# A change to a kernel

A Trainium2 kernel in raw Bass. Each change is traced through the code before it is run; then its result is given, and at the end why.

## The inputs

From the reference program:

~~~python
kernel_name = 'mk_decoder_preln_d2_seqx_r8_a07fb5'
~~~

The reference program's inputs, by name, type and shape:

~~~text
x: float32 [1, 1024, 128]
ctx_768: float32 [1, 6404, 96]
L0_attn_w_q: float32 [128, 128]
L0_attn_w_k: float32 [128, 128]
L0_attn_w_v: float32 [128, 128]
L0_attn_w_o: float32 [128, 128]
L0_xattn_wq: float32 [128, 128]
L0_xattn_bq: float32 [128]
L0_xattn_wk: float32 [96, 128]
L0_xattn_bk: float32 [128]
L0_xattn_wv: float32 [96, 128]
L0_xattn_bv: float32 [128]
L0_xattn_wo: float32 [128, 128]
L0_xattn_bo: float32 [128]
L0_ffn_rw1: float32 [128, 512]
L0_ffn_rb1: float32 [512]
L0_ffn_rw2: float32 [512, 8]
L0_ffn_rb2: float32 [8]
L0_ffn_W1: float32 [8, 128, 512]
L0_ffn_b1: float32 [8, 512]
L0_ffn_W2: float32 [8, 512, 128]
L0_ffn_b2: float32 [8, 128]
L1_attn_Wq: float32 [128, 128]
L1_attn_bq: float32 [128]
L1_attn_Wdown: float32 [128, 32]
L1_attn_bdown: float32 [32]
L1_attn_Wup: float32 [32, 256]
L1_attn_bup: float32 [256]
L1_attn_Wout: float32 [128, 128]
L1_attn_bout: float32 [128]
L1_xattn_w_q: float32 [128, 1024]
L1_xattn_w_kv: float32 [96, 2048]
L1_xattn_w_out: float32 [1024, 128]
L1_xattn_b_out: float32 [128]
L1_ffn_Wg: float32 [128, 8]
L1_ffn_bg: float32 [8]
L1_ffn_W1: float32 [8, 128, 512]
L1_ffn_W2: float32 [8, 512, 128]
L1_ffn_W3: float32 [8, 128, 512]
~~~

## The kernel

This version passes the check below. Parts that the changes do not touch are left out, as marked.

~~~python
from contextlib import ExitStack
import numpy as np
import concourse.bass as bass
from concourse import mybir
from concourse.alu_op_type import AluOpType as ALU
F32, BF16, F32R = mybir.dt.float32, mybir.dt.bfloat16, mybir.dt.float32r
ACT = mybir.ActivationFunctionType
AX = mybir.AxisListType.X
P = 128
T, D = 1024, 128
TT = T // P
HALF = 512
HALVES = T // HALF
HEADS, DH = 16, D // 16
NCTX, DC = 6404, 96
KT = -(-NCTX // P)
NPAD = KT * P
LAST_ROWS = NCTX - (KT - 1) * P
EPS = 1e-5
MASKED = -1e30
GROUP = 4
GROUPS = HEADS // GROUP
PARTS = 3
ONE_ROW = PARTS * 32
DH2 = 64
FF, FC, EXPERTS = 512, 4, 8
LATENT = 32
class Mem:
    def __init__(self, nc, stack, prefix):
        self.nc, self.stack, self.prefix, self.sems = nc, stack, prefix, []
        stack.callback(self.zero_semaphores)
    def zero_semaphores(self):
        if self.sems:
            self.nc.clear_and_free_semaphores(self.sems)
            self.nc.all_engine_barrier()
    def sb(self, name, shape, dtype=F32):
        return self.stack.enter_context(self.nc.sbuf_tensor(f"{self.prefix}_{name}", shape, dtype))
    def sem(self, name):
        self.sems.append(self.nc.alloc_semaphore(name=f"{self.prefix}_{name}"))
        return self.sems[-1]
def chained(engine, sem):
    count = [0]
    def step(instruction):
        count[0] += 1
        instruction.then_inc(sem, 1)
        engine.wait_ge(sem, count[0])
    return step
def flat(t):
    return t.rearrange("p a b -> p (a b)")
def layernorm(nc, name, x, xn, xnT, ident, PS):
    with ExitStack() as stack:
# ... lines 52 to 62 left out
        def _(dve):
            step = chained(dve, chain)
            step(dve.tensor_reduce(stat[:, :], x[:, :, :], AX, ALU.add))
            step(dve.tensor_scalar(stat[:, :], stat[:, :], 1.0 / D, None, ALU.mult))
            step(dve.tensor_tensor(xn[:, :, :], x[:, :, :], stat[:, :].unsqueeze(2).to_broadcast([P, TT, D]),
                                   ALU.subtract))
# ... lines 69 to 77 left out
        def _(pool):
            pool.memset(power[:, :], -0.5).then_inc(power_set, 1)
            pool.wait_ge(power_set, 1)
            pool.wait_ge(var_ready, 1)
            pool.tensor_tensor(rstd[:, :], var[:, :], power[:, :], ALU.pow).then_inc(rstd_ready, 1)
        @block.tensor
        def _(pe):
            pe.wait_ge(xn_ready, 1)
            for t in range(TT):
                i = pe.transpose(PS[:, t // 4, (t % 4) * P:(t % 4 + 1) * P], xn[:, t, :], ident[:, :])
                if t % 4 == 3:
                    i.then_inc(turned, 1)
        @block.scalar
        def _(act):
            act.wait_ge(turned, 2)
            act.activation(xnT[:, HALF:T], PS[:, 1, :], ACT.Copy).then_inc(copied, 1)
def project_small_heads(nc, name, m, PS, keysT, krows, nkeys, wk, wv, qsrcT, wq, bq, kparts, qparts, Vall):
# ... lines 95 to 97 left out
    with ExitStack() as stack:
# ... lines 99 to 109 left out
        def _(pe):
            for n, (kind, c, w) in enumerate(fills):
                if n >= 2:
                    pe.wait_ge(biased_ok, n - 1)
# ... lines 114 to 118 left out
            for t in range(ntiles):
                b = t // 4
                if t % 4 == 0 and b >= 4:
                    pe.wait_ge(v_copied, b - 3)
                i = pe.matmul(PS[:, 4 + b % 4, (t % 4) * P:(t % 4 + 1) * P], keysT[0:krows, t * P:(t + 1) * P], wv,
# ... lines 124 to 127 left out
        def _(act):
            for n, (kind, c, w) in enumerate(fills):
                act.wait_ge(filled, n + 1)
                if n >= 2:
                    act.wait_ge(part3, n - 1)
                    act.wait_ge(out[n % 2], 16 * PARTS * (n // 2))
                act.activation(biased[:, n % 2, 0:w], PS[:, n % 2, 0:w], ACT.Identity,
                               bias=bq if kind == "q" and bq is not None else 0.0).then_inc(biased_ok, 1)
                act.wait_ge(biased_ok, n + 1)
                act.activation(parts[:, n % 2, 0, 0:w], biased[:, n % 2, 0:w], ACT.Copy).then_inc(part1, 1)
                act.wait_ge(rest1, n + 1)
                act.activation(parts[:, n % 2, 1, 0:w], rest[:, n % 2, 0:w], ACT.Copy).then_inc(part2, 1)
        @block.vector
        def _(dve):
            for n, (kind, c, w) in enumerate(fills):
                dve.wait_ge(part1, n + 1)
                dve.tensor_tensor(rest[:, n % 2, 0:w], biased[:, n % 2, 0:w], parts[:, n % 2, 0, 0:w],
# ... lines 145 to 155 left out
        def _(pool):
            pool.memset(Vall[:, 0:ntiles, :, DH:DH + 1], 1.0).then_inc(ones_set, 1)
            if nkeys % P:
                pool.wait_ge(ones_set, 1)
                pool.memset(Vall[:, ntiles - 1, :, DH:DH + 1], 0.0).then_inc(ones_set, 1)
                pool.wait_ge(ones_set, 2)
                pool.memset(Vall[0:nkeys % P, ntiles - 1, :, DH:DH + 1], 1.0).then_inc(ones_set, 1)
        @block.sync
        def _(sp):
            for n, (kind, c, w) in enumerate(fills):
                sp.wait_ge(part3, n + 1)
                dst = qparts if kind == "q" else kparts
                for j in range(PARTS):
                    sp.dma_start(dst[j, :, c:c + w], parts[:, n % 2, j, 0:w]).then_inc(out[n % 2], 16)
            for b in range(2):
                sp.wait_ge(out[b], 16 * PARTS * ((len(fills) - b + 1) // 2))
def attend_small_heads(nc, name, PS, ident, identb, ones_col, nkeys, kparts, qparts, Vall, O, causal=None):
# ... lines 173 to 175 left out
    WIDE = 4 * HALF
    max_chunks = []
    for j in range(GROUP):
        for qt in range(TT):
            n = P * (qt + 1) if causal else nkeys
            for piece, c in enumerate(range(0, n, WIDE)):
                max_chunks.append((j, qt, c, min(WIDE, n - c), piece))
    pieces = 1 + max(c[4] for c in max_chunks)
    NMAX, NEXP = len(max_chunks), GROUP * ntiles
    def halves(kt):
        return [hf for hf in range(HALVES) if not causal or kt * P < (hf + 1) * HALF]
    last_tile = [max(kt for kt in range(ntiles) if hf in halves(kt)) for hf in range(HALVES)]
    LOADS = 2 * PARTS * PARTS
    PSf = PS[:, :, :].rearrange("p a b -> p (a b)")
    with ExitStack() as stack:
# ... lines 191 to 206 left out
        ZEROS = 5
        @block.gpsimd
        def _(pool):
            pool.memset(Kst[:, :, :], 0.0).then_inc(zeroed, 1)
            pool.memset(Qst[:, :, :], 0.0).then_inc(zeroed, 1)
            pool.memset(Vst[:, :, :, :], 0.0).then_inc(zeroed, 1)
            pool.memset(prob[:, :, :], 0.0).then_inc(zeroed, 1)
            pool.wait_ge(zeroed, 4)
            pool.memset(Kst[ONE_ROW:ONE_ROW + 1, :, 0:nkeys], 1.0).then_inc(zeroed, 1)
            pool.wait_ge(zeroed, ZEROS)
            with pool.Fori(0, GROUPS) as g:
                pool.tensor_copy(Vst[:, :, :, 0:DH + 1],
                                 Vall[:, 0:ntiles, bass.ds(g * GROUP, GROUP), :]).then_inc(staged, 1)
                pool.wait_ge(pv_done, (g + 1) * ntiles)
        @block.sync
        def _(sp):
            sp.wait_ge(zeroed, ZEROS)
            def load(rows):
                for j in range(PARTS):
                    for i in range(PARTS):
                        r = 32 * j + 8 * i
                        for part, stack_, src in ((j, Kst, kparts), (i, Qst, qparts)):
                            w = npad if stack_ is Kst else T
                            sp.dma_start(stack_[r:r + DH, :, 0:w], src[part, rows, 0:w].rearrange(
                                "(h d) n -> d h n", d=DH)).then_inc(loaded, 16)
# ... lines 232 to 236 left out
        def _(pe):
            pe.wait_ge(zeroed, ZEROS)
            with pe.Fori(0, GROUPS) as g:
                pe.wait_ge(loaded, (g + 1) * (16 * LOADS))
                for c, (j, qt, k0, w, _) in enumerate(max_chunks):
                    if c >= 2:
                        pe.wait_ge(max_reduced, g * NMAX + (c - 1))
                    for k in range(k0, k0 + w, HALF):
                        n = min(HALF, k0 + w - k)
                        at = (c % 2) * WIDE + k - k0
                        diagonal = causal and k + n == P * (qt + 1)
                        i = pe.matmul(PSf[:, at:at + n], Qst[:, j, qt * P:(qt + 1) * P], Kst[:, j, k:k + n],
                                      start=True, stop=True)
# ... lines 250 to 262 left out
                def weigh(kt):
                    pe.wait_ge(exped, g * NEXP + GROUP * (kt + 1))
                    for hf in halves(kt):
                        for j in range(GROUP):
                            i = pe.matmul(PS[32 * j:32 * j + 32, 6 + hf, :], Vst[:, kt, j, :],
                                          prob[:, (kt % 2) * GROUP + j, hf * HALF:(hf + 1) * HALF],
                                          start=(kt == 0), stop=(kt == last_tile[hf]), tile_position=(0, 32 * j))
                    i.then_inc(pv_done, 1)
                for kt in range(ntiles):
                    for j in range(GROUP):
# ... lines 273 to 275 left out
                        for hf in halves(kt):
                            first = kt * P - hf * HALF
                            diagonal = bool(causal) and first >= 0
                            i = pe.matmul(PS[:, 2 * (n % 3) + hf, :], Kst[:, j, kt * P:(kt + 1) * P],
                                          Qst[:, j, hf * HALF:(hf + 1) * HALF], start=True, stop=not diagonal)
# ... lines 281 to 295 left out
        def _(act):
            act.wait_ge(zeroed, ZEROS)
            with act.Fori(0, GROUPS) as g:
# ... lines 299 to 302 left out
                for kt in range(ntiles):
                    for j in range(GROUP):
                        n = kt * GROUP + j
                        act.wait_ge(scored, g * NEXP + (n + 1))
                        if j == 0 and kt >= 2:
                            act.wait_ge(pv_done, g * ntiles + (kt - 1))
                        h0 = halves(kt)[0]
# ... lines 310 to 316 left out
        def _(dve):
            with dve.Fori(0, GROUPS) as g:
                for c, (j, qt, k0, w, piece) in enumerate(max_chunks):
                    dve.wait_ge(max_scored, g * NMAX + (c + 1))
                    at = (c % 2) * WIDE
# ... lines 322 to 325 left out
                for j in (2, 3):
                    dve.wait_ge(top_turned, g * GROUP + (j + 1))
                    dve.tensor_scalar(Qst[ONE_ROW:ONE_ROW + 1, j, :], PSf[ONE_ROW:ONE_ROW + 1, j * T:(j + 1) * T],
                                      -1.0, None, ALU.mult).then_inc(top_negated, 1)
                dve.wait_ge(out_turned, g + 1)
                turned = PSf[:, 0:T].rearrange("p (t j c) -> p t j c", t=TT, j=GROUP)
# ... lines 332 to 337 left out
def attend_context_heads(nc, name, PS, ident, kparts, qparts, Vall, O):
    scale = 1.0 / float(np.sqrt(DH))
    WIDE = 4 * HALF
    CHUNK = 4
    NCH = -(-KT // CHUNK)
    NEXP = GROUP * KT
    first_items = [(j, qt, k0, min(WIDE, NCTX - k0), k0 // WIDE)
                   for j in range(GROUP) for qt in range(TT) for k0 in range(0, NCTX, WIDE)]
    FIRST_PIECES = -(-NCTX // WIDE)
    items = [(c, j, qt) for c in range(NCH) for j in range(GROUP) for qt in range(TT)]
    NMAX, NFIRST = len(items), len(first_items)
    BEHIND = 5
    PER_STEP = 8
    ORDER = ("max", 0, "max", "max", 1, "max", "half 0", "max", 2, "max", "half 1", "max", 3, "max")
    plan, taken = [], 0
    for kt in range(KT):
        n = 0
        while n < PER_STEP and items[taken][0] * CHUNK + BEHIND <= kt:
            n, taken = n + 1, taken + 1
        plan.append(items[taken - n:taken])
    left = items[taken:]
    def width(c):
        return min(CHUNK * P, NCTX - c * CHUNK * P)
    def loads_of(c, n):
        return n * ((NCH + 1 - c % 2) // 2) + (c // 2 + 1)
    PSf = PS[:, :, :].rearrange("p a b -> p (a b)")
    with ExitStack() as stack:
# ... lines 365 to 383 left out
        ZEROS = 5
        @block.gpsimd
        def _(pool):
            pool.memset(Kst[:, :, :], 0.0).then_inc(zeroed, 1)
            pool.memset(Qnext[:, :, :], 0.0).then_inc(zeroed, 1)
            pool.memset(Vst[:, :, :, :], 0.0).then_inc(zeroed, 1)
            pool.wait_ge(zeroed, 4)
            pool.memset(Kst[ONE_ROW:ONE_ROW + 1, :, 0:NCTX], 1.0).then_inc(zeroed, 1)
            pool.wait_ge(zeroed, ZEROS)
            with pool.Fori(0, GROUPS) as g:
                pool.tensor_copy(Vst[:, :, :, 0:DH + 1],
                                 Vall[:, 0:KT, bass.ds(g * GROUP, GROUP), :]).then_inc(staged, 1)
                pool.wait_ge(pv_done, (g + 1) * KT)
        @block.sync
        def _(sp):
            def load(stack_, src, rows, cols, done):
                for j in range(PARTS):
                    for i in range(PARTS):
                        r = 32 * j + 8 * i
                        part = j if stack_ is Kst else i
                        sp.dma_start(stack_[r:r + DH, :, cols], src[part, rows, cols].rearrange(
                            "(h d) n -> d h n", d=DH)).then_inc(done, 16)
# ... lines 406 to 408 left out
            with sp.Fori(0, GROUPS - 1) as g:
# ... lines 410 to 412 left out
                for c in range(NCH):
                    end = min(KT, (c + 1) * CHUNK)
                    sp.wait_ge(scored, g * NEXP + GROUP * end)
                    load(Kst, kparts, rows, slice(c * CHUNK * P, end * P), chunk_loaded[c % 2])
        @block.tensor
        def _(pe):
            LOADS = 16 * PARTS * PARTS
            def turn(n):
                pe.wait_ge(top_ready, n)
                for j in range(GROUP):
                    if j >= 2:
                        pe.wait_ge(top_negated, (n - 1) * GROUP + (j - 1))
                    for t in range(TT):
                        at = (j % 2) * T + t * P
                        i = pe.matmul(PSf[ONE_ROW:ONE_ROW + 1, at:at + P], top[:, j * TT + t:j * TT + t + 1],
                                      ident[:, :], start=True, stop=True, tile_position=(0, ONE_ROW))
                    i.then_inc(top_turned, 1)
            def group(g, last):
                done = [0]
                def take_max(item):
# ... lines 433 to 435 left out
                    if n == 0:
                        pe.wait_ge(q_loaded, (g + 2) * LOADS)
                        pe.wait_ge(normed, g + 1)
                    if j == 0 and qt == 0:
                        pe.wait_ge(chunk_loaded[c % 2], loads_of(c, g) * LOADS)
                    if n >= 2:
# ... lines 442 to 445 left out
                def score(kt, j):
                    n = kt * GROUP + j
                    if n >= 2:
                        pe.wait_ge(exped, g * NEXP + (n - 1))
                    for hf in range(HALVES):
                        i = pe.matmul(PS[:, 2 * (n % 2) + hf, :], Kst[:, j, kt * P:(kt + 1) * P],
                                      Qst[:, j, hf * HALF:(hf + 1) * HALF], start=True, stop=True)
                    i.then_inc(scored, 1)
                def weigh(kt, hf):
                    if hf == 0:
                        pe.wait_ge(exped, g * NEXP + GROUP * (kt + 1))
                    for j in range(GROUP):
                        i = pe.matmul(PS[32 * j:32 * j + 32, 4 + hf, :], Vst[:, kt, j, :],
                                      prob[:, (kt % 2) * GROUP + j, hf * HALF:(hf + 1) * HALF],
                                      start=(kt == 0), stop=(kt == KT - 1), tile_position=(0, 32 * j))
                    if hf == 1:
                        i.then_inc(pv_done, 1)
# ... lines 463 to 492 left out
            pe.wait_ge(k_loaded, LOADS)
            for n, (j, qt, k0, w, _) in enumerate(first_items):
                if n >= 2:
                    pe.wait_ge(first_reduced, n - 1)
# ... lines 497 to 507 left out
        def _(act):
            def move(n):
                act.wait_ge(q_loaded, n * (16 * PARTS * PARTS))
                for j in range(GROUP):
                    act.activation(Qst[:, j, :], Qnext[:, j, :], ACT.Copy).then_inc(q_moved, 1)
            def negate(n):
                act.wait_ge(q_moved, n * GROUP)
                for j in range(0, GROUP, 2):
                    act.wait_ge(top_turned, (n - 1) * GROUP + (j + 1))
                    if j >= 2:
                        act.wait_ge(top_negated, (n - 1) * GROUP + j)
                    act.activation(Qst[ONE_ROW:ONE_ROW + 1, j, :], PSf[ONE_ROW:ONE_ROW + 1, 0:T],
                                   ACT.Copy, scale=-1.0).then_inc(top_negated, 1)
            def group(g, last):
                for kt in range(KT):
                    for j in range(GROUP):
                        n = kt * GROUP + j
                        act.wait_ge(scored, g * NEXP + (n + 1))
                        if j == 0 and kt >= 2:
                            act.wait_ge(pv_done, g * KT + (kt - 1))
                        act.activation(prob[:, (kt % 2) * GROUP + j, :],
# ... lines 529 to 541 left out
        def _(dve):
            def negate(n):
                dve.wait_ge(q_moved, n * GROUP)
                for j in range(1, GROUP, 2):
                    dve.wait_ge(top_turned, (n - 1) * GROUP + (j + 1))
                    dve.wait_ge(top_negated, (n - 1) * GROUP + j)
                    dve.tensor_scalar(Qst[ONE_ROW:ONE_ROW + 1, j, :], PSf[ONE_ROW:ONE_ROW + 1, T:2 * T],
                                      -1.0, None, ALU.mult).then_inc(top_negated, 1)
            def finish(g):
                dve.wait_ge(out_turned, g + 1)
                turned = PSf[:, 6 * HALF:8 * HALF].rearrange("p (t j c) -> p t j c", t=TT, j=GROUP)
                dve.reciprocal(inv[:, :, :], turned[:, :, :, DH:DH + 1].rearrange("p t j c -> p t (j c)")
                               ).then_inc(inverted, 1)
                dve.wait_ge(inverted, g + 1)
                rows = slice(g * 32, g * 32 + 32) if isinstance(g, int) else bass.ds(g * 32, 32)
                dve.tensor_tensor(O[:, :, rows].rearrange("p t (j d) -> p t j d", d=DH),
                                  turned[:, :, :, 0:DH], inv[:, :, :].unsqueeze(3).to_broadcast([P, TT, GROUP, DH]),
                                  ALU.mult).then_inc(normed, 1)
            dve.memset(Qst[:, :, :], 0.0).then_inc(zeroed, 1)
            for n, (j, qt, k0, w, piece) in enumerate(first_items):
                dve.wait_ge(first_scored, n + 1)
                at = (n % 2) * WIDE
# ... lines 564 to 569 left out
            with dve.Fori(0, GROUPS - 1) as g:
                for n, (c, j, qt) in enumerate(items):
                    dve.wait_ge(max_scored, g * NMAX + (n + 1))
                    dve.tensor_reduce(top_piece[:, j * TT + qt, c:c + 1], PS[:, 6 + n % 2, 0:width(c)], AX,
# ... lines 574 to 579 left out
def project_out(nc, name, PS, O, x, w, bias_row, ones_row, ident):
    with ExitStack() as stack:
        m = Mem(nc, stack, name)
        OT = m.sb("OT", [P, T])
# ... lines 584 to 586 left out
        def _(pe):
            for t in range(TT):
                i = pe.transpose(PS[:, t // 4, (t % 4) * P:(t % 4 + 1) * P], O[:, t, :], ident[:, :])
                if t % 4 == 3:
                    i.then_inc(turned, 1)
            pe.wait_ge(copied, 2)
            for t in range(TT):
                at = PS[:, 2 + t // 4, (t % 4) * P:(t % 4 + 1) * P]
                i = pe.matmul(at, OT[:, t * P:(t + 1) * P], w, start=True, stop=bias_row is None)
                if bias_row is not None:
                    i = pe.matmul(at, ones_row, bias_row, start=False, stop=True)
            i.then_inc(summed, 1)
        @block.scalar
        def _(act):
            for b in range(2):
                act.wait_ge(turned, b + 1)
                act.activation(OT[:, b * HALF:(b + 1) * HALF], PS[:, b, :], ACT.Copy).then_inc(copied, 1)
        @block.vector
        def _(dve):
            dve.wait_ge(summed, 1)
            dve.tensor_tensor(flat(x[:, :, :]), flat(x[:, :, :]), flat(PS[:, 2:4, :]), ALU.add).then_inc(added, 1)
def attend_over_heads(nc, name, PS, xnT, O, A, ones_row):
    HQ = DH // 2
# ... lines 610 to 630 left out
        def _(sp):
            for dst, src in ((wq[:, :], A["mla_wq"]), (wdown[:, :], A["mla_wdown"]), (wup[:, :], A["mla_wup"]),
                             (bq[:, :], A["mla_bq"]), (bdown[:, :], A["mla_bdown"]), (trig[:, :, :, :], A["trig"])):
                sp.dma_start(dst, src).then_inc(loaded, 16)
# ... lines 635 to 666 left out
        def rope(engine, step, dst, src, a, b, done):
            cos = trig[:, 0, :, :].unsqueeze(2).to_broadcast([P, TT, HEADS, HQ])
            sin = trig[:, 1, :, :].unsqueeze(2).to_broadcast([P, TT, HEADS, HQ])
            x1, x2 = src[:, :, :, 0:HQ], src[:, :, :, HQ:DH]
            step(engine.tensor_tensor(a, x1, cos, ALU.mult))
            step(engine.tensor_tensor(b, x2, sin, ALU.mult))
            step(engine.tensor_tensor(dst[:, :, :, 0:HQ], a, b, ALU.subtract))
            step(engine.tensor_tensor(a, x1, sin, ALU.mult))
            step(engine.tensor_tensor(b, x2, cos, ALU.mult))
            engine.tensor_tensor(dst[:, :, :, HQ:DH], a, b, ALU.add).then_inc(done, 1)
# ... lines 677 to 728 left out
def attend_wide_heads(nc, name, PS, ident, ctxT, xnT, x, O, A, ones_row):
    scale = DH2 ** -0.5
    KF = -(-NPAD // HALF)
    VF = -(-KT // 4)
    MF = -(-NCTX // HALF)
    PAIRS = HEADS // 2
# ... lines 735 to 740 left out
    def plan_of(last):
        spread = finish + ([] if last else prepare)
        plan = []
        for kt in range(KT):
            items = [("v", f) for f in range(1, VF) if kt == max(1, 4 * f - 3)]
            if kt == 4 * VF - 3 and not last:
                items.append(("next v", 0))
            end = -(-len(spread) * (kt + 1) // STEPS)
            plan.append(items + spread[min(len(spread), -(-len(spread) * kt // STEPS)):min(len(spread), end)])
        return plan
    STEPS = KT - 1
    plans = {last: plan_of(last) for last in (False, True)}
    orders = {last: [item for items in plans[last] for item in items] for last in (False, True)}
    copies_of = {"q": 2, "k": 1, "v": 1, "next v": 1, "m": 0, "y": 0}
    def copies_to(order, i):
        return sum(copies_of[item[0]] for item in order[:i])
    NFIRST, NSIDE = len(first), len(orders[False])
    CFIRST, COPIES = copies_to(first, NFIRST), copies_to(orders[False], NSIDE)
    PSf = PS[:, :, :].rearrange("p a b -> p (a b)")
    SIDE = 6
    with ExitStack() as stack:
# ... lines 762 to 782 left out
        def side_base(h):
            return h * NSIDE + NFIRST
        def copies_base(h):
            return h * COPIES + CFIRST
        def buffer(u, kt):
            return (u * KT + kt) % 2
        def value_slot(item, u):
            return ((u + (item[0] == "next v")) * VF + item[1]) % 2
        @block.gpsimd
        def _(pool):
            for n, (at, value) in enumerate((
                    (kB[DH2:P, :, :].bitcast(F32), 0.0), (qB[DH2:P, :, :].bitcast(F32), 0.0),
                    (kB[DH2:DH2 + 1, :, 0:NCTX].bitcast(F32), 1.0), (ones_col[:, :], 1.0),
# ... lines 796 to 815 left out
            def load_head(head, u):
                sp.dma_start(wk[:, u, :].unsqueeze(1), A["x1_wk"][:, head, :]).then_inc(w_loaded[u], 16)
                sp.dma_start(wq[:, u, :].unsqueeze(1), A["x1_wq"][:, head, :]).then_inc(w_loaded[u], 16)
            def load_out(head, u):
                sp.dma_start(wo[:, u, :].unsqueeze(1), A["x1_wo"][:, head, :]).then_inc(wo_loaded[u], 16)
            def load_values(cols, u):
                sp.dma_start(wv[:, u, :], A["x1_wv"][:, cols]).then_inc(wv_loaded[u], 16)
# ... lines 823 to 842 left out
        def _(pe):
            def side(item, i, base, v):
                bank = SIDE + i % 2
                if i >= 2:
                    pe.wait_ge(side_freed, base + (i - 1))
                if item[0] == "y":
                    for j in range(2):
                        t = 2 * item[1] + j
                        at = j * (D + 1)
                        pe.matmul(PS[:, bank, at:at + D], head_out[:, t * P:(t + 1) * P], wo[:, 1 - v, :],
                                  start=True, stop=True)
                        ins = pe.matmul(PS[:, bank, at + D:at + D + 1], prob_sum[:, v, t * P:(t + 1) * P],
                                        ones_col[:, :], start=True, stop=True)
                elif item[0] == "q":
                    ins = pe.matmul(PS[:, bank, :], wq[:, v, :], xnT[:, item[1] * HALF:(item[1] + 1) * HALF],
                                    start=True, stop=True)
                elif item[0] == "k":
                    c = item[1] * HALF
                    w = min(HALF, NPAD - c)
                    ins = pe.matmul(PS[:, bank, 0:w], wk[:, v, :], ctxT[0:DC, c:c + w], start=True, stop=True)
                elif "v" in item[0]:
                    w = wv[:, v if item[0] == "next v" else 1 - v, :]
                    for t in range(4 * item[1], min(KT, 4 * item[1] + 4)):
                        ins = pe.matmul(PS[:, bank, t % 4 * P:(t % 4 + 1) * P], ctxT[0:DC, t * P:(t + 1) * P], w,
                                        start=True, stop=True)
                else:
                    qt, c = item[1], item[2] * HALF
                    w = min(HALF, NCTX - c)
                    ins = pe.matmul(PS[:, bank, 0:w], qA[:, v, qt * P:(qt + 1) * P], kA[:, v, c:c + w],
                                    start=True, stop=True)
                ins.then_inc(side_filled, 1)
            def turn(n):
                pe.wait_ge(top_ready, n)
                for t in range(TT):
                    i = pe.matmul(PSf[DH2:DH2 + 1, SIDE * HALF + t * P:SIDE * HALF + (t + 1) * P], top[:, t:t + 1],
                                  ident[:, :], start=True, stop=True, tile_position=(0, DH2))
                i.then_inc(top_turned, 1)
            def head(p, u, h, last):
                v = 1 - u
                plan, order = plans[last], orders[last]
                done = [0]
                pe.wait_ge(top_negated, h + 1)
                pe.wait_ge(wo_loaded[u], (p + 1) * 16)
                pe.wait_ge(wv_loaded[u], (p + 1) * 16)
                if not last:
                    pe.wait_ge(w_loaded[v], (p + 1 + u) * 32)
                    pe.wait_ge(wv_loaded[v], (p + 1 + u) * 16)
                def take(item):
                    if item == ("y", 0):
                        pe.wait_ge(out_copied, h + 1)
                        pe.wait_ge(summed, h * KT + 2)
                    side(item, done[0], side_base(h), v)
                    done[0] += 1
                def score(kt, hf):
                    at = PS[:, 2 * (kt % 2) + hf, :]
                    pe.matmul(at, kA[:, u, kt * P:(kt + 1) * P], qA[:, u, hf * HALF:(hf + 1) * HALF],
                              start=True, stop=False)
                    return pe.matmul(at, kB[:, u, kt * P:(kt + 1) * P], qB[:, u, hf * HALF:(hf + 1) * HALF],
                                     start=False, stop=True)
                def weigh(kt, part):
                    f, b = kt // 4, buffer(u, kt)
                    for hf in range(HALVES):
                        i = pe.matmul(PS[:, 4 + hf, :], vals[:, value_slot(("v", f), u), kt % 4, :],
                                      part[:, b, hf * HALF:(hf + 1) * HALF],
                                      start=(kt == 0 and part is prob_hi), stop=(kt == KT - 1 and part is prob_lo))
                    return i
                def weigh_high(kt):
                    pe.wait_ge(high_ready, h * KT + (kt + 1))
                    if kt == 0:
                        pe.wait_ge(out_copied, h + 1)
                        pe.wait_ge(side_freed, side_base(h))
                    elif kt % 4 == 0:
                        pe.wait_ge(side_freed, side_base(h) + (order.index(("v", kt // 4)) + 1))
                    weigh(kt, prob_hi)
                def weigh_low(kt):
                    pe.wait_ge(low_ready, h * KT + (kt + 1))
                    weigh(kt, prob_lo).then_inc(pv_done, 1)
                for kt in range(KT):
                    items = list(plan[kt])
                    if kt >= 2:
                        pe.wait_ge(exped, h * KT + (kt - 1))
                    for hf in range(HALVES):
                        i = score(kt, hf)
                        if hf == 1:
                            i.then_inc(scored, 1)
                        if items:
                            take(items.pop(0))
                    if kt >= 1:
                        weigh_high(kt - 1)
                    for item in items:
                        take(item)
                    if kt >= 1:
                        weigh_low(kt - 1)
                weigh_high(KT - 1)
                if not last:
                    turn(h + 2)
                weigh_low(KT - 1)
            pe.wait_ge(zeroed, 5)
            pe.wait_ge(bo_loaded, 16)
            pe.wait_ge(w_loaded[0], 32)
            pe.wait_ge(wv_loaded[0], 16)
            for i, item in enumerate(first):
                side(item, i, 0, 0)
            turn(1)
            def pair(p, last):
                for u in range(2):
                    head(p, u, p * 2 + u, last and u == 1)
            with pe.Fori(0, PAIRS - 1) as p:
                pair(p, False)
            pair(PAIRS - 1, True)
            pe.wait_ge(out_copied, HEADS + 1)
            pe.wait_ge(summed, HEADS * KT + 2)
            pe.wait_ge(wo_loaded[0], (PAIRS + 1) * 16)
            for i, item in enumerate(finish):
                if i < 2:
                    pe.wait_ge(side_freed, side_base(HEADS - 1) + len(orders[True]))
                side(item, i, side_base(HEADS - 1) + len(orders[True]), 1)
            for t in range(TT):
                i = pe.matmul(PS[:, t // 4, (t % 4) * P:(t % 4 + 1) * P], ones_row, bo[:, :], start=True, stop=True)
            i.then_inc(bias_summed, 1)
        @block.scalar
        def _(act):
            def side(item, i, h, v):
                if not copies_of[item[0]]:
                    return
                bank = SIDE + i % 2
                act.wait_ge(side_filled, (i + 1) if h is None else side_base(h) + (i + 1))
                if item[0] == "q":
                    cols = slice(item[1] * HALF, (item[1] + 1) * HALF)
                    act.activation(qA[:, v, cols], PS[:, bank, :], ACT.Copy).then_inc(side_copied, 1)
                    act.activation(qB[0:DH2, v, cols], PS[0:DH2, bank, :], ACT.Copy).then_inc(side_copied, 1)
                elif item[0] == "k":
                    c = item[1] * HALF
                    w = min(HALF, NPAD - c)
                    act.activation(kA[:, v, c:c + w], PS[:, bank, 0:w], ACT.Copy).then_inc(side_copied, 1)
                else:
                    f = item[1]
                    k = min(4, KT - 4 * f)
                    if h is not None and f != 1:
                        act.wait_ge(pv_done, h * KT + (4 * f - 4 if f else 4 * VF - 4))
                    act.activation(vals[:, value_slot(item, 1 - v), 0:k, 0:DH2],
                                   PS[:, bank, 0:k * P].rearrange("p (t c) -> p t c", t=k)[:, :, 0:DH2],
                                   ACT.Copy).then_inc(side_copied, 1)
            def negate(n, v):
                act.wait_ge(top_turned, n)
                act.activation(qB[DH2:DH2 + 1, v, :], PSf[DH2:DH2 + 1, SIDE * HALF:(SIDE + 2) * HALF], ACT.Copy,
                               scale=-1.0).then_inc(top_negated, 1)
            def head(p, u, h, last):
                plan = plans[last]
                done = 0
                for kt in range(KT):
# ... lines 994 to 1011 left out
            act.wait_ge(out_copied, 1)
            for i, item in enumerate(first):
                side(item, i, None, 0)
            negate(1, 0)
            def pair(p, last):
                for u in range(2):
                    head(p, u, p * 2 + u, last and u == 1)
            with act.Fori(0, PAIRS - 1) as p:
                pair(p, False)
            pair(PAIRS - 1, True)
        @block.vector
        def _(dve):
            def side(item, i, base, copied, outputs, v):
                bank = SIDE + i % 2
                if item[0] == "q":
                    cols = slice(item[1] * HALF, (item[1] + 1) * HALF)
                    dve.wait_ge(side_copied, copied)
                    dve.tensor_tensor(qA[DH2:P, v, cols], PS[DH2:P, bank, :], qA[DH2:P, v, cols].bitcast(F32),
                                      ALU.subtract).then_inc(side_freed, 1)
                elif item[0] == "k":
                    c = item[1] * HALF
                    w = min(HALF, NPAD - c)
                    dve.wait_ge(side_copied, copied)
                    dve.tensor_tensor(kB[0:DH2, v, c:c + w], PS[0:DH2, bank, 0:w],
                                      kA[0:DH2, v, c:c + w].bitcast(F32), ALU.subtract).then_inc(side_freed, 1)
                elif "v" in item[0]:
                    k, slot = min(4, KT - 4 * item[1]), value_slot(item, 1 - v)
                    dve.wait_ge(side_copied, copied)
                    dve.tensor_tensor(vals[:, slot, 0:k, DH2:2 * DH2],
                                      PS[:, bank, 0:k * P].rearrange("p (t c) -> p t c", t=k)[:, :, 0:DH2],
                                      vals[:, slot, 0:k, 0:DH2].bitcast(F32), ALU.subtract).then_inc(side_freed, 1)
                elif item[0] == "m":
                    qt, f = item[1], item[2]
                    w = min(HALF, NCTX - f * HALF)
                    dve.wait_ge(side_filled, base + (i + 1))
                    dve.tensor_reduce(top_piece[:, qt, f:f + 1], PS[:, bank, 0:w], AX, ALU.max).then_inc(side_freed, 1)
                else:
                    k = item[1]
                    y = PS[:, bank, 0:2 * (D + 1)].rearrange("p (u c) -> p u c", u=2)
                    dve.wait_ge(side_filled, base + (i + 1))
                    dve.reciprocal(inv[:, :, :], y[:, :, D:D + 1]).then_inc(inverted, 1)
                    dve.wait_ge(inverted, outputs + (k + 1))
                    dve.tensor_tensor(scaled[:, :, :], y[:, :, 0:D], inv[:, :, :].to_broadcast([P, 2, D]),
                                      ALU.mult).then_inc(side_freed, 1)
                    dve.wait_ge(side_freed, base + (i + 1))
                    dve.tensor_tensor(x[:, 2 * k:2 * k + 2, :], x[:, 2 * k:2 * k + 2, :], scaled[:, :, :],
                                      ALU.add).then_inc(added, 1)
                    dve.wait_ge(added, outputs + (k + 1))
            def maximum(freed):
                dve.wait_ge(side_freed, freed)
                dve.tensor_reduce(top[:, :], top_piece[:, :, :], AX, ALU.max).then_inc(top_ready, 1)
            dve.wait_ge(out_copied, 1)
            for i, item in enumerate(first):
                side(item, i, 0, copies_to(first, i + 1), None, 0)
            maximum(NFIRST)
            def low(h, u, kt):
                b = buffer(u, kt)
                dve.wait_ge(exped, h * KT + (kt + 1))
                dve.tensor_tensor(prob_lo[:, b, :], prob[:, b, :], prob_hi[:, b, :].bitcast(F32),
                                  ALU.subtract).then_inc(low_ready, 1)
            def pair(p, last):
                for u in range(2):
                    h = p * 2 + u
                    end = last and u == 1
                    done = 0
                    for kt in range(KT):
                        if kt >= 1:
                            low(h, u, kt - 1)
                        for item in plans[end][kt]:
                            side(item, done, side_base(h), copies_base(h) + copies_to(orders[end], done + 1),
                                 h * len(finish), 1 - u)
                            done += 1
                    if not end:
                        maximum(side_base(h) + NSIDE)
                    low(h, u, KT - 1)
            with dve.Fori(0, PAIRS - 1) as p:
                pair(p, False)
            pair(PAIRS - 1, True)
            for i, item in enumerate(finish):
                side(item, i, side_base(HEADS - 1) + len(orders[True]), None, HEADS * len(finish), 1)
            dve.wait_ge(bias_summed, 1)
            dve.tensor_tensor(flat(x[:, :, :]), flat(x[:, :, :]), flat(PS[:, 0:2, :]), ALU.add).then_inc(bias_added, 1)
def experts(nc, name, PS, ident, xn, xnT, x, A, ones_row, second):
    W = 3
    with ExitStack() as stack:
        m = Mem(nc, stack, name)
        bias_g = m.sb("bias_g", [1, EXPERTS])
        wg = m.sb("wg", [P, FC, EXPERTS])
        if not second:
            rw1, rb1 = m.sb("rw1", [P, FF]), m.sb("rb1", [P, FC])
            b1, b2 = m.sb("b1", [P, 2, FC]), m.sb("b2", [1, EXPERTS, D])
            router = m.sb("router", [P, FC, T])
        w1 = m.sb("w1", [P, 2, FF])
        w2 = m.sb("w2", [P, 2, FC, D])
        w3 = m.sb("w3", [P, 2, FF]) if second else None
        hid = m.sb("hid", [P, FC, T])
        act_a = m.sb("act_a", [P, 2, HALF])
        scaled = m.sb("scaled", [P, TT, D])
        xs, xsT = m.sb("xs", [P, TT, D]), m.sb("xsT", [P, T])
        sc = m.sb("sc", [P, TT, EXPERTS])
        order, hot1, hot2, key = (m.sb(n, [P, TT, EXPERTS]) for n in ("order", "hot1", "hot2", "key"))
        gates = m.sb("gates", [P, TT, EXPERTS])
        m1, m2, kmax, e2, g1 = (m.sb(n, [P, TT]) for n in ("m1", "m2", "kmax", "e2", "g1"))
        small, w_loaded = m.sem("small"), [m.sem("w_loaded0"), m.sem("w_loaded1")]
        order_set, r_filled, r_done, sc_filled = m.sem("order_set"), m.sem("r_filled"), m.sem("r_done"), m.sem("sc_filled")
        chain, diff_ready, e2_ready, gated = m.sem("chain"), m.sem("diff_ready"), m.sem("e2_ready"), m.sem("gated")
        h_filled, a_done, h_done, y_filled, y_scaled, y_added = (
            m.sem("h_filled"), m.sem("a_done"), m.sem("h_done"), m.sem("y_filled"), m.sem("y_scaled"), m.sem("y_added"))
        xs_ready, xs_turned, xs_copied = m.sem("xs_ready"), m.sem("xs_turned"), m.sem("xs_copied")
        block = stack.enter_context(nc.Block())
        FILLS = FC * HALVES
        n_small = 2 if second else 5
        @block.sync
        def _(sp):
            sp.dma_start(bias_g[:, :], A[name + "_bg"]).then_inc(small, 16)
            if second:
                sp.dma_start(wg[:, 0, :], A[name + "_wg"]).then_inc(small, 16)
            else:
                for dst, src in ((wg[:, :, :], "_wg"), (rw1[:, :], "_rw1"), (rb1[:, :], "_rb1"),
                                 (b2[:, :, :], "_b2")):
                    sp.dma_start(dst, A[name + src]).then_inc(small, 16)
            def load(e, u):
                sp.dma_start(w1[:, u, :].unsqueeze(1), A[name + "_w1"][:, e, :]).then_inc(w_loaded[u], 16)
                sp.dma_start(w2[:, u, :, :].unsqueeze(1), A[name + "_w2"][:, e, :, :]).then_inc(w_loaded[u], 16)
                if second:
                    sp.dma_start(w3[:, u, :].unsqueeze(1), A[name + "_w3"][:, e, :]).then_inc(w_loaded[u], 16)
                else:
                    sp.dma_start(b1[:, u, :].unsqueeze(1), A[name + "_b1"][:, e, :]).then_inc(w_loaded[u], 16)
# ... lines 1140 to 1146 left out
        def _(pool):
            for e in range(EXPERTS):
                pool.memset(order[:, :, e:e + 1], float(EXPERTS - e)).then_inc(order_set, 1)
        @block.tensor
        def _(pe):
# ... lines 1152 to 1168 left out
            with pe.Fori(0, EXPERTS // 2) as i2:
                for u in range(2):
# ... lines 1171 to 1191 left out
                    for t in range(TT):
                        at = PS[:, 4 + t // 4, (t % 4) * P:(t % 4 + 1) * P]
                        for c in range(FC):
                            i = pe.matmul(at, hid[:, c, t * P:(t + 1) * P], w2[:, u, c, :], start=(c == 0),
                                          stop=second and c == FC - 1)
                        if not second:
                            i = pe.matmul(at, ones_row, b2[:, bass.ds(e, 1), :].rearrange("k a n -> k (a n)"),
# ... lines 1199 to 1231 left out
        def _(dve):
            step = chained(dve, chain)
            full = [P, TT, EXPERTS]
            def wide(a):
                return a[:, :].unsqueeze(2).to_broadcast(full)
# ... lines 1237 to 1239 left out
            for top, hot in ((m1, hot1), (m2, hot2)):
# ... lines 1241 to 1244 left out
                step(dve.tensor_tensor(hot[:, :, :], order[:, :, :], wide(kmax), ALU.is_equal))
                if hot is hot1:
                    step(dve.tensor_scalar(key[:, :, :], hot[:, :, :], -3e38, None, ALU.mult))
                    step(dve.tensor_tensor(sc[:, :, :], sc[:, :, :], key[:, :, :], ALU.add))
            dve.tensor_tensor(e2[:, :], m2[:, :], m1[:, :], ALU.subtract).then_inc(diff_ready, 1)
            dve.wait_ge(e2_ready, 1)
            step(dve.tensor_scalar(g1[:, :], e2[:, :], 1.0, None, ALU.add))
            step(dve.reciprocal(g1[:, :], g1[:, :]))
            step(dve.tensor_tensor(e2[:, :], e2[:, :], g1[:, :], ALU.mult))
# ... lines 1254 to 1281 left out
def decoder(nc, A, out):
    with ExitStack() as stack:
        m = Mem(nc, stack, "k")
        PS = stack.enter_context(nc.psum_tensor("PS", [P, 8, HALF], F32))
        x, xn, xnT = m.sb("x", [P, TT, D]), m.sb("xn", [P, TT, D]), m.sb("xnT", [P, T])
        O = m.sb("O", [P, TT, D])
# ... lines 1288 to 1291 left out
        kparts = nc.dram_tensor("kparts", (PARTS, P, NPAD), BF16, kind="Internal").ap()
        qparts = nc.dram_tensor("qparts", (PARTS, P, T), BF16, kind="Internal").ap()
        kparts0 = nc.dram_tensor("kparts0", (PARTS, P, T), BF16, kind="Internal").ap()
        qparts0 = nc.dram_tensor("qparts0", (PARTS, P, T), BF16, kind="Internal").ap()
        with ExitStack() as s0:
# ... lines 1297 to 1305 left out
                def _(sp):
                    sp.dma_start(x[:, :, :], A["x"].rearrange("(t p) d -> p t d", p=P)).then_inc(loaded, 16)
                    sp.dma_start(w[:, :, :], A["self_w"]).then_inc(loaded, 16)
                    sp.dma_start(ctxT[:, :], A["ctxT"]).then_inc(loaded, 16)
                    sp.wait_ge(loaded, 48)
# ... lines 1311 to 1326 left out
            layernorm(nc, "norm0", x, xn, xnT, ident, PS)
            project_small_heads(nc, "proj0", a, PS, xnT, P, T, w[:, 1, :], w[:, 2, :], xnT, w[:, 0, :], None,
                                kparts0, qparts0, Vall)
            attend_small_heads(nc, "att0", PS, ident, identb, None, T, kparts0, qparts0, Vall, O,
                               causal={"by_query": by_query, "by_key": by_key})
            project_out(nc, "out0", PS, O, x, w[:, 3, :], None, ones_row, ident)
        with ExitStack() as s0:
            a = Mem(nc, s0, "cross")
# ... lines 1335 to 1342 left out
                def _(sp):
                    for dst, src in ((w[:, :, :], "x0_w"), (wkv[:, :, :], "x0_wkv"), (bq[:, :], "x0_bq"),
                                     (bo[:, :], "x0_bo")):
                        sp.dma_start(dst, A[src]).then_inc(loaded, 16)
                    sp.wait_ge(loaded, 64)
# ... lines 1348 to 1363 left out
                def _(sp):
                    sp.dma_start(wout[:, :], A["mla_wout"]).then_inc(loaded, 16)
                    sp.dma_start(bout[:, :], A["mla_bout"]).then_inc(loaded, 16)
                    sp.wait_ge(loaded, 32)
# ... lines 1368 to 1373 left out
        with ExitStack() as s1:
            b = Mem(nc, s1, "end")
            stored = b.sem("stored")
            block = s1.enter_context(nc.Block())
            @block.sync
            def _(sp):
                sp.dma_start(out.rearrange("o (t p) d -> p (o t) d", p=P), x[:, :, :]).then_inc(stored, 16)
                sp.wait_ge(stored, 16)
def layouts(i):
    def arr(n):
        return np.asarray(i[n])
    def rows(a, c):
        return a.reshape(c, P, -1).transpose(1, 0, 2)
# ... lines 1387 to 1392 left out
    def twice(w):
        w = w.reshape(w.shape[0], HEADS, DH2)
        return np.concatenate([np.concatenate([w, w], axis=2), z((w.shape[0], 1, 2 * DH2), np.float32)], axis=1)
    wo = z((2, DH2, 1 + HEADS, D), np.float32)
    wo[:, :, 1:] = arr("L1_xattn_w_out").reshape(HEADS, DH2, D).transpose(1, 0, 2)
    freq = 1.0 / 10000.0 ** (np.arange(0, DH, 2, dtype=np.float32) / DH)
    angle = (np.arange(T, dtype=np.float32)[:, None] * freq.astype(np.float32)[None, :]).astype(np.float32)
    trig = np.stack([np.cos(angle), np.sin(angle)]).astype(np.float32).reshape(2, TT, P, DH // 2).transpose(2, 0, 1, 3)
    return {
        "x": arr("x")[0], "ctxT": ctxT,
        "self_w": np.stack([arr("L0_attn_w_" + c).T for c in "qkvo"], axis=1),
        "x0_w": np.stack([arr("L0_xattn_wq"), arr("L0_xattn_wo")], axis=1),
        "x0_wkv": np.stack([np.concatenate([arr("L0_xattn_w" + c), arr("L0_xattn_b" + c)[None]]) for c in "kv"], axis=1),
        "x0_bq": arr("L0_xattn_bq")[:, None], "x0_bo": arr("L0_xattn_bo")[None],
        "f0_bg": arr("L0_ffn_rb2")[None], "f0_wg": rows(arr("L0_ffn_rw2"), FC), "f0_rw1": arr("L0_ffn_rw1"),
        "f0_rb1": arr("L0_ffn_rb1").reshape(FC, P).T, "f0_b1": arr("L0_ffn_b1").reshape(EXPERTS, FC, P).transpose(2, 0, 1),
        "f0_b2": arr("L0_ffn_b2")[None], "f0_w1": arr("L0_ffn_W1").transpose(1, 0, 2),
        "f0_w2": arr("L0_ffn_W2").reshape(EXPERTS, FC, P, D).transpose(2, 0, 1, 3),
        "mla_wq": arr("L1_attn_Wq"), "mla_bq": arr("L1_attn_bq")[None], "mla_wdown": arr("L1_attn_Wdown"),
        "mla_bdown": arr("L1_attn_bdown")[:, None],
        "mla_wup": np.concatenate([arr("L1_attn_Wup"), arr("L1_attn_bup")[None]]),
        "mla_wout": arr("L1_attn_Wout"), "mla_bout": arr("L1_attn_bout")[None], "trig": trig,
        "x1_wq": twice(arr("L1_xattn_w_q")), "x1_wk": twice(wkv[:, :inner]), "x1_wv": np.concatenate([wkv[:, inner:], z((DC, P - DH2), np.float32)], axis=1),
        "x1_wo": wo.reshape(2 * DH2, 1 + HEADS, D), "x1_bo": arr("L1_xattn_b_out")[None],
        "f1_bg": arr("L1_ffn_bg")[None], "f1_wg": arr("L1_ffn_Wg"), "f1_w1": arr("L1_ffn_W1").transpose(1, 0, 2),
        "f1_w3": arr("L1_ffn_W3").transpose(1, 0, 2),
        "f1_w2": arr("L1_ffn_W2").reshape(EXPERTS, FC, P, D).transpose(2, 0, 1, 3),
    }
def kernel(**inputs):
# ... lines 1422 to 1425 left out
    for name, a in layouts(inputs).items():
        a = np.ascontiguousarray(a)
        arrays[f"in_{name}"] = a
        A[name] = nc.dram_tensor(f"in_{name}", a.shape, mybir.dt.from_np(a.dtype), kind="ExternalInput").ap()
    out = nc.dram_tensor("out_x", (1, T, D), F32, kind="ExternalOutput").ap()
# ... lines 1431 to 1434 left out
~~~

## The check

Each version is built for the chip and then run in the instruction-level simulator with its race detector on. The run must end, and the outputs must be finite and agree with the reference within bounds. A version can fail by a data race, a semaphore race, a deadlock, NaN or inf, wrong values, a read of memory that it has not written, or a refusal by the build. The simulator fills memory that was never written with NaN and refuses most reads of bytes that still belong to an earlier tile.

## Change 1, to the kernel above

~~~diff
--- before.py
+++ after.py
@@ -929,10 +929,9 @@
                             take(items.pop(0))
                     if kt >= 1:
                         weigh_high(kt - 1)
+                        weigh_low(kt - 1)
                     for item in items:
                         take(item)
-                    if kt >= 1:
-                        weigh_low(kt - 1)
                 weigh_high(KT - 1)
                 if not last:
                     turn(h + 2)
@@ -1075,9 +1074,11 @@
                     end = last and u == 1
                     done = 0
                     for kt in range(KT):
-                        if kt >= 1:
-                            low(h, u, kt - 1)
-                        for item in plans[end][kt]:
+                        for n, item in enumerate(plans[end][kt] + [None] * 2):
+                            if n == 2 and kt >= 1:
+                                low(h, u, kt - 1)
+                            if item is None:
+                                continue
                             side(item, done, side_base(h), copies_base(h) + copies_to(orders[end], done + 1),
                                  h * len(finish), 1 - u)
                             done += 1
~~~

### Trace

1. The diff, hunk by hunk.
- Hunk 1 (PE, `head` in `attend_wide_heads`): `weigh_low(kt - 1)` moves up to directly after `weigh_high(kt - 1)`, ahead of the remaining `take(item)` calls. Touches `low_ready`, `pv_done`, `side_freed`, `side_filled`, PSUM banks 4/5 and 6/7.
- Hunk 2 (DVE, `pair`): `low(h, u, kt - 1)` moves from before the side items into a loop over `plans[end][kt] + [None] * 2`, guarded by `n == 2`. Touches `low_ready`, `exped`, `prob_lo`, and the order of `side_freed` increments.

2. When does `low` run now? The list has L + 2 entries, L = `len(plans[end][kt])`, with indices 0 to L + 1.
- L = 0: `[None, None]`, n = 0, 1. `n == 2` is never reached and `low(kt - 1)` is skipped.
- L = 1: `[item, None, None]`, n = 2 is the second None. The guard precedes `continue`, so `low` runs once.
- L ≥ 2: `low` runs after two items.
Everything depends on whether some kt ≥ 1 has an empty plan.

3. Numbers. KT = ceil(6404/128) = 51, VF = 13, KF = 13, MF = 13, STEPS = 50. The definitions of `finish`, `prepare` and `first` (lines 735 to 740) and the ACT `head` loop (994 to 1011) are left out. The printed lines fix the size of `finish`: a "y" item adds into `x[:, 2 * k:2 * k + 2, :]`, TT = 8, and the waits count `outputs + (k + 1)` with `h * len(finish)`, which gives 4 items.

4. Non-last plan, kt = 50. With n = len(spread), the slice is `spread[min(n, ceil(n*50/50)) : min(n, end)]` = `spread[n:n]`, empty whatever n is. "v" items sit at `max(1, 4 * f - 3)` for f = 1..12, so kt = 1, 5, ..., 45. "next v" sits at `4 * VF - 3` = 49. So `plans[False][50]` has L = 0, and `low(h, u, 49)` is skipped in head 0. For kt < 50 the plan holds items if `spread` has at least 50 entries; the "m" items (qt, chunk: 8 × 13) point to that, but the finding does not need it.

5. Last plan. `spread = finish`, 4 items: ceil(4·kt/50) steps up at kt = 0, 12, 25, 37. With the "v" steps, most kt (2, 3, 4, 6, ...) have L = 0, so many more `low` calls are lost in head 15.

6. Count for head 0, assuming steps 1 to 49 are non-empty. The DVE runs `low(0)` to `low(48)`: `low_ready` = 49. At kt = 50 nothing runs. Then `maximum(...)`, then `low(h, u, KT - 1)` waits `exped >= 51` and brings `low_ready` to 50.
On the PE, `weigh_low(49)` waits `low_ready >= 50`, placed after `score(50)`. Can `exped` reach 51? ACT needs score 50, already issued, and by the buffer pattern at most `pv_done >= 49`, which `weigh_low(48)` gave. If the unseen ACT lines also guard `prob` on `low_ready`, that needs 49, also met. So `low(50)` can run, writing `prob_lo[:, 0]`, and `weigh_low(49)` is released by it, reading `prob_lo[:, 1]`, which still holds tile 47's low part.

7. Is that read a race? Buffer 1 was last written by `low(47)`, whose increment `weigh_low(47)` waited for. The read is ordered but stale. `low(50)` overwrites buffer 0, read by `weigh_low(48)`; that order runs through `exped` and the unseen ACT waits, as before. `low_ready` has one incrementer, the DVE, whose queue the Trainium skill ("PSUM — Partial Sum Buffer") states is strict FIFO.

8. `weigh_low(50)` in head 0 waits `low_ready >= 51`. `turn(2)` precedes it: `top_ready` comes from `maximum`, ahead of the last `low`, so `top_turned` rises and ACT can negate. The next DVE increment is `low(1, 1, 0)` at kt = 1 of head 1. Before it, the DVE handles `plans[False][0]`, whose slice `spread[0:ceil(n/50)]` is non-empty and begins with `finish`, a "y" item: `dve.wait_ge(side_filled, base + (i + 1))` with base `side_base(1)`. The PE fills that item only in head 1, after `weigh_low(50)`. `low(1, 1, 0)` also waits `exped >= 52`, which needs head 1's first score. The cycle is closed: PE waits on `low_ready` 51, DVE waits on the PE. An earlier empty step would only bring the shortfall forward.

9. Hunk 1 on its own terms. The PE takes up to two items between the score halves, then waits on `low(kt - 1)`; the DVE now handles those same two items first, each needing only `side_filled` or `side_copied` from work already issued. The third item follows on both engines. With ACT, a "v" copy waits `pv_done >= 4f - 4` at kt = 4f − 3; tile 4f − 5 was weighed at step 4f − 4, so it is met. `weigh_high(4f)` waits for the "v" f free, done three steps earlier. Banks, shapes and operands are unchanged.

10. Weighing. The stale `prob_lo` read in step 6 is ordered and would only alter values, and the run never reaches the comparison. The missing `low_ready` increment at kt = 50 occurs on every schedule and leaves the PE short by one at the end of head 0. A race report on a path through the unseen ACT waits is possible but less likely. Forecast: the run deadlocks.

Verdict before the run: it deadlocks (chance of passing: 2 in 100).

### Result

The version deadlocked.

~~~text
DeadlockException: Deadlock detected!
simulate(): machine quiescent with 11 timeline(s) still parked — deadlock:
  Core 0: DVE waits for PE, PE waits for DVE.
  The program has branches, so an instruction said to be still to come may never run.
  Core 0: DVE is stuck at I-19336 (Reciprocal, kernel.py:1051): att2_side_filled (Sem111) is 256 and must be >= 257. PE I-12482 (Matmult, kernel.py:854) adds 1 on each pass of its loop, and PE is stuck in that loop at I-13751; 427 more instructions would add to it.
  Core 0: PE is stuck at I-13751 (Matmult, kernel.py:905): att2_low_ready (Sem109) is 50 and must be >= 51. DVE I-18606 (TensorTensor, kernel.py:1069) adds 1 on each pass of its loop, and DVE is stuck in that loop at I-19336; 163 more instructions would add to it.
  Core 0: SP is stuck at I-21385 (FusedRegOps, just before kernel.py:817): att2_side_filled (Sem111) is 256 and must be >= 374. PE I-12482 (Matmult, kernel.py:854) adds 1 on each pass of its loop, and PE is stuck in that loop at I-13751; 427 more instructions would add to it.
  Core 0: PL is stuck at I-11862 (RegisterA
~~~

## Trying a fix

Steps 4 and 8 found it: `plans[False][50]` is empty, so `[None] * 2` never reaches `n == 2`. PE's `low_ready` stops at 50 of 51 in `weigh_low(50)`, while DVE's head 1 reciprocal wants `side_filled` 257 of 256. A third None makes every step reach index 2.

~~~diff
--- before.py
+++ after.py
@@ -1075,5 +1075,5 @@
                     done = 0
                     for kt in range(KT):
-                        for n, item in enumerate(plans[end][kt] + [None] * 2):
+                        for n, item in enumerate(plans[end][kt] + [None] * 3):
                             if n == 2 and kt >= 1:
                                 low(h, u, kt - 1)
~~~

With L + 3 entries, index 2 exists for every L and occurs once, so `low` runs at each kt from 1 to 50, plus the final call: 51 increments per head. Side items keep their order and `None` entries are skipped. PE takes at most two items before `weigh_low`, matching the DVE. The remaining risk is a race or wait through the left-out ACT lines, above all in head 15's sparse plan; it looks small. Chance of passing: 90 in 100.

The patched version passed the check.

The pass confirms that one `low` call at every kt from 1 to 50, plus the closing one, meets PE's waits in all heads, head 15's sparse plan included. The patch cures the fault and keeps both moves of the change; it gives up nothing. Neither hunk was tested alone, and the patched version was not run on a chip. The race that the forecast feared in left-out ACT lines did not appear.

## Why change 1 failed

The rule comes from the code: the PE's `pe.wait_ge(low_ready, h * KT + (kt + 1))` needs one `low` call per key tile, however many side items a step has. In the passing kernel `if kt >= 1: low(h, u, kt - 1)`, which does not depend on the plan, and the closing `low(h, u, KT - 1)` met it. The count is fixed by the code, so a chip would hang too (not run); the Trainium skill ("Debugging Trainium Hangs") lists unsatisfiable semaphore waits as a cause.

The trace in hindsight. Steps 2 and 4 decided it; step 8 closed the cycle that the message reports. Step 9 is false in "done three steps earlier": "v" f is taken at step 4f − 3 and `weigh_high(4f)` runs at step 4f + 1, four steps later. It is also false in "up to two items between the score halves": one item follows each half, so only the first lies between them. Steps 6 and 7 rested in part on left-out ACT waits, and step 6 also on non-empty plans for kt 1 to 49. The reported count bears out that assumption and shows that ACT delivered `exped` 51; no race was reported first. The stale read of step 6 and the lost calls of step 5 are absent from the patched version.

To carry over. When a call that increments a counted semaphore moves under an index test inside a loop over a list of varying length, run the loop for each length up to the tested index, 0 included, and look for a trip whose list is too short to reach it. Then compare the total increments with the highest value waited for.
